# A change to a kernel

A Trainium2 kernel in raw Bass. Each change is traced through the code before it is run; then its result is given, and at the end why.

## The inputs

The reference program's inputs, by name, type and shape:

~~~text
x: float32 [32, 128, 128]
itok_B_0_8: int32 [32]
fside_Bx8_0: float32 [32, 8]
condB_sharedgateprob: float32 [32]
L0_cond_W1: float32 [10, 128, 32]
L0_cond_b1: float32 [10, 32]
L0_cond_W2: float32 [10, 32, 128]
L0_cond_b2: float32 [10, 128]
L0_cond_gamma: float32 [10, 128]
L0_cond_beta: float32 [10, 128]
L0_attn_W_in: float32 [4, 512, 128]
L0_attn_conv_w: float32 [4, 256, 4]
L0_attn_conv_b: float32 [4, 256]
L0_attn_W_x: float32 [4, 40, 256]
L0_attn_W_dt: float32 [4, 256, 8]
L0_attn_b_dt: float32 [4, 256]
L0_attn_A_log: float32 [4, 256, 16]
L0_attn_Dp: float32 [4, 256]
L0_attn_W_out: float32 [4, 128, 256]
L0_attn_ln_w: float32 [4, 128]
L0_attn_ln_b: float32 [4, 128]
L0_cond2_Wg: float32 [8, 128, 512]
L0_cond2_Wu: float32 [8, 128, 512]
L0_cond2_Wd: float32 [8, 512, 128]
L0_cond2_Sg: float32 [128, 512]
L0_cond2_Su: float32 [128, 512]
L0_cond2_Sd: float32 [512, 128]
L0_ffn_wg: float32 [128, 8]
L0_ffn_w_gate: float32 [8, 128, 512]
L0_ffn_w_down: float32 [8, 512, 128]
~~~

## The kernel

This version passes the check below. Parts that the changes do not touch are left out, as marked.

~~~python
import concourse.bass as bass
from concourse import mybir
from contextlib import ExitStack
NSEQ, T, D = 32, 128, 128
NL, DI, NS, NTAP = 4, 256, 16, 4
DTR = 8
NX = 2 * NS + DTR
G = 4
NG = NSEQ // G
TOK = G * T
NH = DI // 128
NIT = NL * NG
ADP, NLANG = 32, 10
NE, F, NF = 8, 512, 4
NE1 = NE + 1
CAP = 2 * NSEQ * T // NE
NSLOT = NE * CAP
NCH = CAP // 128
EPS = 1e-5
CR = 8
NDA, NHB, NGB, NDB = 4, 4, 4, 2
NK = NS // 2
NSTEP = NH * NK
NCK, CKS = 4, NS // 4
WUSE = 9
# ... lines 26 to 34 stand in the diff
ALU, ACT, AX = mybir.AluOpType, mybir.ActivationFunctionType, mybir.AxisListType
ds = bass.ds
def setup_phase(nc, A, K, M):
    ctx = ExitStack()
    with ctx:
        def sb(name, shape, dt=f32):
            return ctx.enter_context(nc.sbuf_tensor(name, shape, dt))
        def sem(name):
            return ctx.enter_context(nc.semaphore(name))
        NAB = 4
        ids = sb("ids", [1, NSEQ], i32)
        xg = [sb(f"xg{p}", [128, G, D]) for p in range(NAB)]
        w12 = [sb(f"ad_w12{p}", [128, G, ADP + D + 1]) for p in range(NAB)]
        gb = [sb(f"ad_gb{p}", [128, G, 2, D]) for p in range(NAB)]
        xT = sb("ad_xT", [128, TOK])
        hT = sb("ad_hT", [64, TOK])
        y = sb("ad_y", [128, G, D])
        nrm = sb("ad_nrm", [128, G, D])
        stats = sb("ad_stats", [128, G, 6])
        mv = sb("ad_mv", [128, G, 2])
        vare = sb("ad_vare", [128, G])
        rstd = sb("ad_rstd", [128, G])
        spare = sb("ad_spare", [128, 1])
        wraw = sb("wraw", [128, NL, DI])
        cwb = sb("cwb", [128, NL * NTAP * DI])
        taps = sb("taps", [128, NL, NTAP, DI])
        diags = sb("diags", [128, NL, NH, 128])
        psT = ctx.enter_context(nc.psum_tensor("ad_psT", [128, 512], f32))
        psH = ctx.enter_context(nc.psum_tensor("ad_psH", [128, 512], f32))
        psA = ctx.enter_context(nc.psum_tensor("ad_psA", [128, 512], f32))
        ids_ld, raw_ld, w_ld, moe_ld, ad_ld = sem("ids_ld"), sem("raw_ld"), sem("w_ld"), sem("moe_ld"), [sem(f"ad_ld{p}") for p in range(NAB)]
        cst, tapped, kept, xTd, xTc, hTd, hTc, summed = (sem(n) for n in ("cst", "tapped", "kept", "xTd", "xTc", "hTd", "hTc", "summed"))
        ysum, stat, var_ok, rstd_ok, normed, placed, pch, a_ok = (
            sem(n) for n in ("ysum", "stat", "var_ok", "rstd_ok", "normed", "placed", "pch", "a_ok"))
        NAD = 1 + 2 * G
        with nc.Block() as block:
            @block.sync
            def _(sp):
                sp.dma_start(ids[:, :], A["ids"]).then_inc(ids_ld, 16)
                sp.wait_ge(ids_ld, 16)
                sp.sem_inc(placed, CR)
                def load(j, p):
                    g = NAB * j + p
                    sp.wait_ge(placed, CR + g + 1 - NAB)
                    sp.dma_start(xg[p][:, :, :], A["x"][ds(g * G, G), :, :].rearrange("b t d -> t b d")).then_inc(ad_ld[p], 16)
                    for q in range(G):
                        lid = sp.value_load(ids[0:1, ds(g * G + q, 1)], min_val=0, max_val=NLANG - 1)
                        one = ds(lid, 1)
                        sp.dma_start(w12[p][:, q, :], A["W12"][one, :, :].rearrange("o h a -> (o h) a")).then_inc(ad_ld[p], 16)
                        sp.dma_start(gb[p][:, q, :, :], A["gb"][one, :, :].broadcast_to([128, 2, D])).then_inc(ad_ld[p], 16)
                with sp.Fori(0, NG // NAB) as j:
# ... lines 86 to 92 left out
            def _(act):
# ... lines 94 to 105 left out
                def adapter(j, p):
# ... lines 107 to 109 left out
                    act.activation(xT[:, :], psT[:, :], ACT.Copy).then_inc(xTc, 1)
# ... lines 111 to 115 left out
                with act.Fori(0, NG // NAB) as j:
# ... lines 117 to 120 left out
            def _(pool):
# ... lines 122 to 127 left out
                pool.sem_inc(rstd_ok, CR)
# ... lines 129 to 143 left out
                with pool.Fori(0, NG) as g:
                    pool.wait_ge(stat, CR + g + 1)
                    pool.tensor_tensor(vare[:, :], mv[:, :, 1], K["eps"][:, :], ALU.add).then_inc(var_ok, 1)
                    pool.wait_ge(var_ok, g + 1)
                    pool.tensor_tensor(rstd[:, :], vare[:, :], K["nhalf"][:, :], ALU.pow).then_inc(rstd_ok, 1)
            @block.tensor
            def _(pe):
# ... lines 151 to 171 left out
                with pe.Fori(0, NG // NAB) as j:
# ... lines 173 to 175 left out
            def _(dve):
# ... lines 177 to 182 left out
                dve.tensor_scalar(K["wbc"][:, NE, :], K["sgp"][:, :], -1.0, 1.0, ALU.mult, ALU.add).then_inc(a_ok, 1)
# ... lines 184 to 186 left out
                dve.tensor_copy(K["wbc"][:, NE, :], K["sgp"][:, :])
                def adapter(j, p):
                    g = NAB * j + p
                    dve.wait_ge(summed, CR + g + 1)
                    dve.tensor_tensor(y[:, :, :], xg[p][:, :, :], psA[:, :].rearrange("p (q d) -> p q d", q=G), ALU.add).then_inc(ysum, 1)
                    dve.wait_ge(ysum, CR + g + 1)
                    for q in range(G):
                        ins = dve.bn_stats(stats[:, q, :], y[:, q, :])
                    ins.then_inc(normed, 1)
                    dve.wait_ge(normed, CR + 2 * g + 1)
                    dve.memset(spare[:, :], 0.0)
                    for q in range(G):
                        ins = dve.bn_aggr(mv[:, q, :], stats[:, q, :])
                    ins.then_inc(stat, 1)
                    dve.wait_ge(stat, CR + g + 1)
                    for q in range(G):
                        ins = dve.scalar_tensor_tensor(out=nrm[:, q, :], in0=y[:, q, :], scalar=mv[:, q, 0:1], in1=gb[p][:, q, 0, :], op0=ALU.subtract, op1=ALU.mult)
                    ins.then_inc(normed, 1)
                    dve.wait_ge(normed, CR + 2 * g + 2)
                    dve.wait_ge(rstd_ok, CR + g + 1)
                    for q in range(G):
                        ins = dve.scalar_tensor_tensor(out=K["h_res"][:, ds(g * G + q, 1), :].rearrange("p o d -> p (o d)"), in0=nrm[:, q, :], scalar=rstd[:, q:q + 1], in1=gb[p][:, q, 1, :], op0=ALU.mult, op1=ALU.add)
                    ins.then_inc(placed, 1)
                with dve.Fori(0, NG // NAB) as j:
                    for p in range(NAB):
                        adapter(j, p)
def mamba_phase(nc, A, K, M):
    ctx = ExitStack()
    with ctx:
        def sb(name, shape, dt=f32):
            return ctx.enter_context(nc.sbuf_tensor(name, shape, dt))
        def sem(name):
            return ctx.enter_context(nc.semaphore(name))
        wo, par, negA, xnT = (M[n] for n in ("wo", "par", "negA", "xnT"))
        h_res, ident = K["h_res"], K["ident"]
        wcur = sb("wcur", [128, NTAP + 1, DI])
        wxcur = sb("wxcur", [128, NH, NX])
        wdcur = sb("wdcur", [64, DI])
        diag = [sb(f"diag{p}", [128, NH, 128]) for p in range(2)]
        parc = sb("parc", [128, 8])
        Acur = [sb(f"Acur{p}", [128, NH * NS]) for p in range(2)]
        stats = sb("stats", [128, G, 6])
        mv = sb("mv", [128, G, 2])
        vare = sb("vare", [128, G])
        rstd = sb("rstd", [128, G])
        negm = sb("negm", [128, G])
        nmr = sb("nmr", [128, G])
        spare = sb("spare", [128, 1])
        xc = sb("xc", [128, G, D])
# ... lines 236 to 241 stand in the diff
        yg = [sb(f"yg{p}", [128, NH, TOK]) for p in range(2)]
        Bt = sb("Bt", [128, NS, TOK])
        Ct = sb("Ct", [128, NS, TOK])
        dA = [sb(f"dA{b}", [128, 2, G, T]) for b in range(NDA)]
        hh = [sb(f"hh{b}", [128, 2, TOK]) for b in range(NHB)]
        gg = [sb(f"gg{b}", [128, 2, TOK]) for b in range(NGB)]
        dB = [ctx.enter_context(nc.psum_tensor(f"psdB{b}", [128, 2, TOK], f32)) for b in range(NDB)]
        psU = [ctx.enter_context(nc.psum_tensor(f"psU{c}", [128, TOK], f32)) for c in range(NH)]
# ... lines 250 to 258 stand in the diff
            body(0, 0, False, True)
            with eng.Fori(0, (NIT - 2) // 2) as j:
                body(2 * j + 1, 1, True, True)
                body(2 * j + 2, 0, True, True)
            body(NIT - 1, 1, True, False)
            last()
        def use(b, c):
            if isinstance(b, int) and b == NIT - 1:
                c -= OUTP
            if isinstance(b, int) and b <= 0:
                return CR + 1 + (WUSE - 1) * (b + 1) + c - (c > OUTP)
            return CR + WUSE * b + WUSE - 1 + c
        def at_least(eng, sm, v):
            if not (isinstance(v, int) and v <= CR):
                eng.wait_ge(sm, v)
        with nc.Block() as block:
            @block.sync
            def _(sp):
                def weights(t, p):
                    lay = ds(t // NG % NL, 1)
                    sp.dma_start(wcur[:, 0:NTAP, :], A["taps"][lay, :, :].rearrange("o m (k d) -> m (o k) d", k=NTAP)).then_inc(wcur_ld, 16)
                    sp.dma_start(wcur[:, NTAP, :], A["W_inT"][lay, :, DI:2 * DI].rearrange("o m d -> (o m) d")).then_inc(wcur_ld, 16)
                    sp.dma_start(wxcur[:, :, :], A["W_xT"][lay, :, :].rearrange("o (c p) r -> p (o c) r", p=128)).then_inc(wcur_ld, 16)
                    sp.dma_start(wdcur[32:32 + DTR, :], A["W_dtT"][lay, :, :].rearrange("o r d -> (o r) d")).then_inc(wcur_ld, 16)
                    sp.dma_start(diag[p][:, :, :], A["diags"][lay, :, :].rearrange("o p (c d) -> p (o c) d", c=NH)).then_inc(wcur_ld, 16)
                def keep_rows(t, p):
                    sp.wait_ge(wfree, use(t - 1, 5))
                    sp.dma_start(A["rows"][p], xd[0:2 * NS, :]).then_inc(kept_ok, 16)
                    sp.wait_ge(kept_ok, 16 * (t + 1))
                def spread(t, p, j):
                    n = NSTEP * (t - 1) + NK + (CKS // 2) * (j + 1)
                    for tile, at, ld, freed in ((Bt, 0, b_ld[j], dbu), (Ct, NS, c_ld[j], prod)):
                        if not (isinstance(t, int) and t == 0):
                            sp.wait_ge(freed, CR + n)
                        sp.dma_start(tile[:, CKS * j:CKS * (j + 1), :].rearrange("p s t -> p (s t)"),
                                     A["rows"][p, at + CKS * j:at + CKS * (j + 1), :].rearrange("s t -> (s t)").unsqueeze(0).broadcast_to([128, CKS * TOK])).then_inc(ld, 16)
                def first():
                    weights(0, 0)
                    keep_rows(0, 0)
                    for j in range(NCK):
                        spread(0, 0, j)
                    sp.wait_ge(wready, use(-1, 7 - 1) + 1)
                    weights(1, 1)
                def body(i, p, prev, more):
                    if not more:
                        return
                    keep_rows(i + 1, 1 - p)
                    for j in range(NCK):
                        if j == 2:
                            sp.wait_ge(wready, use(i, 6) + 1)
# ... lines 309 to 311 left out
                loop(sp, body, first, lambda: sp.wait_ge(wcur_ld, 80 * (NIT + 1)))
            @block.tensor
            def _(pe):
                for sm in (wready, red, skipped):
                    pe.sem_inc(sm, CR)
                def work(b, c):
                    at_least(pe, wfree, use(b, c))
                def skip(i, p, c):
                    at_least(pe, ycopied, CR + NH * i + c)
                    pe.matmul(psY[:, :], lhsT=diag[p][:, c, :], rhs=u[p][:, c, :], start=True, stop=False).then_inc(skipped, 1)
                def sum_states(n, k):
                    pe.wait_ge(prod, CR + n + 1)
# ... lines 324 to 326 left out
                def out_projection(b, p):
                    pe.wait_ge(ygated, CR + NH * b)
                    if isinstance(b, int):
                        pe.wait_ge(wfree, use(b, OUTP) - 1)
                    else:
                        work(b, OUTP)
                    for q in range(G):
                        for c in range(NH):
                            ins = pe.matmul(psW[:, q * T:(q + 1) * T], lhsT=yg[p][:, c, q * T:(q + 1) * T],
                                            rhs=wo[:, ds((b - 1) // NG * NH + c, 1), :].rearrange("p o m -> p (o m)"), start=(c == 0), stop=(c == NH - 1))
                    ins.then_inc(wready, 1)
                def transposes(t):
                    pe.wait_ge(centred, CR + t + 1)
                    work(t - 2, 8)
                    for q in range(G):
                        ins = pe.transpose(psW[:, q * T:(q + 1) * T], xc[:, q, :], ident[:, :])
                    ins.then_inc(wready, 1)
                def pre(t, what, p):
                    b, c = t - 1, int(what[-1] == "1")
                    if what in ("x0", "x1"):
# ... lines 347 to 349 left out
                        for k in range(NTAP):
                            ins = pe.matmul(psW[:, :], lhsT=wcur[:, k, c * 128:(c + 1) * 128], rhs=xnT[:, :, k:k + T], start=(k == 0), stop=(k == NTAP - 1))
                        ins.then_inc(wready, 1)
                    if what in ("z0", "z1"):
                        work(b, 2 + c)
                        pe.matmul(psW[:, :], lhsT=wcur[:, NTAP, c * 128:(c + 1) * 128], rhs=xnT[:, :, NTAP - 1:NTAP - 1 + T], start=True, stop=True).then_inc(wready, 1)
                    if what == "bcdt":
                        work(b, 4)
                        pe.wait_ge(silu_ok, CR + t + 1)
                        for c in range(NH):
                            ins = pe.matmul(psW[0:NX, :], lhsT=wxcur[:, c, :], rhs=u[p][:, c, :], start=(c == 0), stop=(c == NH - 1))
                        ins.then_inc(wready, 1)
                    if what in ("dt0", "dt1"):
                        work(b, 5 + c)
                        pe.matmul(psW[:, :], lhsT=wdcur[32:32 + DTR, c * 128:(c + 1) * 128], rhs=xd[32:32 + DTR, :], start=True, stop=True).then_inc(wready, 1)
# ... lines 365 to 370 left out
                def body(i, p, prev, more):
                    for k in range(NSTEP):
# ... lines 373 to 375 left out
                        for what in PE_AT.get(k, ()):
                            if more:
                                pre(i + 1, what, 1 - p)
                            if prev and what == "out":
# ... lines 380 to 382 left out
                def last():
                    pe.wait_ge(ygated, CR + NH * NIT)
                    pe.wait_ge(wfree, use(NIT - 1, OUTP + 1) - 1)
                    for q in range(G):
                        for c in range(NH):
                            ins = pe.matmul(psW[:, q * T:(q + 1) * T], lhsT=yg[1][:, c, q * T:(q + 1) * T], rhs=wo[:, (NL - 1) * NH + c, :], start=(c == 0), stop=(c == NH - 1))
                    ins.then_inc(wready, 1)
                loop(pe, body, first, last)
            @block.scalar
            def _(act):
                for sm in (par_ok, soft_ok, exp_ok, ln_ok, da, wfree, silu_ok, centred, placed, ycopied):
                    act.sem_inc(sm, CR)
                def centre(t):
                    act.wait_ge(rstd_ok, CR + t + 1)
                    at_least(act, wready, use(t - 3, 8) + 1)
                    for q in range(G):
                        ins = act.activation(xc[:, q, :], h_res[:, ds(t % NG * G + q, 1), :].rearrange("p o d -> p (o d)"), ACT.Identity, scale=rstd[:, q:q + 1], bias=nmr[:, q:q + 1])
                    ins.then_inc(centred, 1)
                def pre(t, what, p):
                    b, c = t - 1, int(what[-1] == "1")
                    if what == "params":
                        lay = ds(t // NG, 1)
                        if not (isinstance(t, int) and t == 0):
                            act.wait_ge(wfree, use(t - 2, 7))
                        at_least(act, da, CR + NSTEP * (t - 1))
                        act.activation(parc[:, :], par[:, lay, :].rearrange("p o v -> p (o v)"), ACT.Copy)
                        act.activation(Acur[p][:, :], negA[:, lay, :].rearrange("p o v -> p (o v)"), ACT.Copy).then_inc(par_ok, 1)
                        act.wait_ge(par_ok, CR + t + 1)
                    if what == "norm":
                        act.wait_ge(wready, use(t - 2, 8) + 1)
                        act.activation(xnT[:, :, NTAP - 1:NTAP - 1 + T], psW[:, :].rearrange("p (q t) -> p q t", q=G), ACT.Identity,
                                       scale=parc[:, 0:1], bias=parc[:, 1:2]).then_inc(wfree, 1)
                    if what in ("x0", "x1"):
                        act.wait_ge(wready, use(b, c) + 1)
                        if c == 0:
                            at_least(act, skipped, CR + NH * (t - 1))
                            at_least(act, dtu_ok, CR + t)
                        act.activation(u[p][:, c, :], psW[:, :], ACT.Identity, bias=parc[:, 2 + c:3 + c]).then_inc(wfree, 1)
                    if what in ("z0", "z1"):
                        act.wait_ge(wready, use(b, 2 + c) + 1)
                        at_least(act, ygated, CR + NH * (t - 1))
                        act.activation(sz[p][:, c, :], psW[:, :], ACT.Copy).then_inc(wfree, 1)
                    if what == "silu":
                        act.wait_ge(wfree, use(b, 4))
                        act.activation(u[p][:, :, :], u[p][:, :, :], ACT.Silu).then_inc(silu_ok, 1)
                        act.activation(sz[p][:, :, :], sz[p][:, :, :], ACT.Silu)
                        act.preload_act_table_set(LNEXP)
                    if what == "bcdt":
                        act.wait_ge(wready, use(b, 4) + 1)
                        at_least(act, kept_ok, 16 * t)
                        act.activation(xd[0:NX, :], psW[0:NX, :], ACT.Copy).then_inc(wfree, 1)
                    if what in ("dt0", "dt1"):
                        act.wait_ge(wready, use(b, 5 + c) + 1)
                        at_least(act, dt_ok, CR + t)
                        act.activation(dt[p][:, c, :, :].rearrange("p q t -> p (q t)"), psW[:, :], ACT.Relu, bias=parc[:, 4 + c:5 + c])
                        act.activation(soft[:, c, :], psW[:, :], ACT.Abs, bias=parc[:, 4 + c:5 + c]).then_inc(wfree, 1)
                    if what == "softplus":
                        flat = soft[:, :, :].rearrange("p c t -> p (c t)")
                        act.wait_ge(wfree, use(b, 7))
                        act.activation(flat, flat, ACT.Exp, scale=-1.0).then_inc(exp_ok, 1)
                        act.wait_ge(exp_ok, CR + t + 1)
                        act.activation(flat, flat, ACT.Ln, bias=1.0).then_inc(ln_ok, 1)
                def place_dtu(t, c):
                    act.wait_ge(dtu_ok, CR + t + 1)
                    at_least(act, dbu, CR + NSTEP * (t - 1) + NK * (c + 1))
                    act.activation(psU[c][:, :], dtu[:, c, :], ACT.Copy).then_inc(placed, 1)
                def copy_sums(i, p, c):
                    act.wait_ge(red, CR + NSTEP * i + NK * (c + 1))
# ... lines 451 to 456 stand in the diff
                        act.wait_ge(dt_ok, CR + i + 1)
                    at_least(act, scan, CR + n + 1 - NDA)
                    c = k // NK
                    for j in range(2):
                        s = c * NS + 2 * (k % NK) + j
                        ins = act.activation(dA[k % NDA][:, j, :, 1:T], dt[p][:, c, :, 1:T], ACT.Exp, scale=Acur[p][:, s:s + 1])
                    ins.then_inc(da, 1)
                def first():
                    centre(0)
                    for k in sorted(ACT_AT):
                        for what in ACT_AT[k]:
                            pre(0, what, 0)
                    centre(1)
                    place_dtu(0, 0)
                def body(i, p, prev, more):
                    for k in range(NSTEP):
                        for what in ACT_AT.get(k, ()):
                            if more:
                                pre(i + 1, what, 1 - p)
                            if more and what == "centre":
                                centre(i + 2)
                            if more and what == "dtu0":
# ... lines 479 to 484 stand in the diff
                                copy_sums(i - 1, 1 - p, 1)
                        decay(i, p, k)
                loop(act, body, first, lambda: copy_sums(NIT - 1, 1, 1))
            @block.vector
            def _(dve):
                for sm in (dbu, scan, stat, moments):
                    dve.sem_inc(sm, CR)
                for b in range(NDA):
                    ins = dve.memset(dA[b][:, :, :, 0:1], 0.0)
                ins.then_inc(zeroed, 1)
                dve.wait_ge(zeroed, 1)
                def input_term(i, k):
                    n, c, s = NSTEP * i + k, k // NK, 2 * (k % NK)
                    if s == 0:
                        dve.wait_ge(placed, CR + NH * i + c + 1)
                    if c == 0 and s % CKS == 0:
                        dve.wait_ge(b_ld[s // CKS], 16 * (i + 1))
                    at_least(dve, scan, CR + n + 1 - NDB)
                    dve.tensor_tensor(dB[k % NDB][:, :, :], psU[c][:, :].unsqueeze(1).broadcast_to([128, 2, TOK]), Bt[:, s:s + 2, :], ALU.mult).then_inc(dbu, 1)
                def scan_step(n, k):
                    dve.wait_ge(da, CR + n + 1)
                    dve.wait_ge(dbu, CR + n + 1)
                    at_least(dve, prod, CR + n + 1 - NHB)
                    dve.tensor_tensor_scan(out=hh[k % NHB][:, :, :].rearrange("p c t -> p (c t)"), data0=dA[k % NDA][:, :, :, :].rearrange("p c q t -> p (c q t)"),
# ... lines 509 to 515 stand in the diff
                    dve.wait_ge(stat, CR + t + 1)
                    at_least(dve, centred, CR + t)
                    dve.memset(spare[:, :], 0.0)
# ... lines 519 to 548 stand in the diff
                    at_least(pool, centred, CR + t)
                    pool.tensor_tensor(vare[:, :], mv[:, :, 1], K["eps"][:, :], ALU.add)
                    pool.tensor_scalar(negm[:, :], mv[:, :, 0], -1.0, None, ALU.mult).then_inc(rs1, 1)
                    pool.wait_ge(rs1, t + 1)
                    pool.tensor_tensor(rstd[:, :], vare[:, :], K["nhalf"][:, :], ALU.pow).then_inc(rs2, 1)
                    pool.wait_ge(rs2, t + 1)
                    pool.tensor_tensor(nmr[:, :], negm[:, :], rstd[:, :], ALU.mult).then_inc(rstd_ok, 1)
                def time_step(t, p):
                    pool.wait_ge(ln_ok, CR + t + 1)
                    flat = dt[p][:, :, :, :].rearrange("p c q t -> p (c q t)")
                    pool.tensor_tensor(flat, flat, soft[:, :, :].rearrange("p c t -> p (c t)"), ALU.add).then_inc(dt_ok, 1)
                def time_input(t, p):
                    pool.wait_ge(dt_ok, CR + t + 1)
# ... lines 562 to 567 stand in the diff
                def first():
                    deviation(0)
                    deviation(1)
                    time_step(0, 0)
                    time_input(0, 0)
                def body(i, p, prev, more):
                    for k in range(NSTEP):
                        n, c, s = NSTEP * i + k, k // NK, 2 * (k % NK)
                        pool.wait_ge(scan, CR + n + 1)
                        if c == 0 and s % CKS == 0:
                            pool.wait_ge(c_ld[s // CKS], 16 * (i + 1))
                        at_least(pool, red, CR + n + 1 - NGB)
                        pool.tensor_tensor(gg[k % NGB][:, :, :], hh[k % NHB][:, :, :], Ct[:, s:s + 2, :], ALU.mult).then_inc(prod, 1)
                        for what in POOL_AT.get(k, ()):
                            if what == "gate1" and prev:
# ... lines 583 to 588 stand in the diff
                                time_step(i + 1, 1 - p)
                            if more and what == "dtu":
                                time_input(i + 1, 1 - p)
                loop(pool, body, first, lambda: gate(NIT - 1, 1, 1))
def dense_phase(nc, A, K, x1_sb):
    ctx = ExitStack()
    with ctx:
        def sb(name, shape, dt=f32):
            return ctx.enter_context(nc.sbuf_tensor(name, shape, dt))
        def sem(name):
            return ctx.enter_context(nc.semaphore("d_" + name))
        NST = NE1 * NF
        NXW, NSG, NAC = 3, 3, 3
        DLAG = 2
        wbc, h_res, ident = K["wbc"], K["h_res"], K["ident"]
        wgu = sb("wgu", [128, NE1, 2, F])
        wdn = sb("wdn", [128, NE1, NF, D])
        xin = [sb(f"xin{p}", [128, G, D]) for p in range(2)]
        x1g = sb("x1g", [128, G, D])
        x1T = [sb(f"x1T{p}", [128, G, T]) for p in range(2)]
        xw = [sb(f"xw{b}", [128, G, T]) for b in range(NXW)]
        sg = [sb(f"sg{b}", [128, TOK]) for b in range(NSG)]
        ac = [sb(f"ac{b}", [128, TOK]) for b in range(NAC)]
        cT = sb("cT", [128, TOK])
        zrow = sb("zrow", [128, NSLOT * D // 128 // 8])
        bank = [ctx.enter_context(nc.psum_tensor(f"d_bank{b}", [128, 512], f32)) for b in range(8)]
        psG, psU, psD, psT, psM = bank[0:2], bank[2:4], bank[4], bank[5], bank[6:8]
        names = "x_ld0 x_ld1 zero zeroed x1 trans xT scaled gated upped silued acted summed sum_ok logits tokens log_ok tok_ok".split()
        Q = {n: sem(n) for n in names}
        w_ld = [sem(f"w_ld{e}") for e in range(NE1)]
        wgu_ld = [sem(f"wgu_ld{e}") for e in range(NE1)]
        zero, zeroed, x1_ok, trans, xT_ok, scaled, gated, upped, silued, acted, summed, sum_ok, logits, tokens, log_ok, tok_ok = (
            Q[n] for n in ("zero zeroed x1 trans xT scaled gated upped silued acted summed sum_ok logits tokens log_ok tok_ok").split())
        x_ld = [Q["x_ld0"], Q["x_ld1"]]
        def at_least(eng, sm, v):
            if not (isinstance(v, int) and v <= CR):
                eng.wait_ge(sm, v)
        def loop(eng, first, body, last):
            first()
            body(0, 0, False, True)
            with eng.Fori(0, NG // 2 - 1) as j:
                body(2 * j + 1, 1, True, True)
                body(2 * j + 2, 0, True, True)
            body(NG - 1, 1, True, False)
            last(NG - 1)
        with nc.Block() as block:
            @block.sync
            def _(sp):
                def load_x(j, p):
                    at_least(sp, x1_ok, CR + 2 * j + p - 1)
                    sp.dma_start(xin[p][:, :, :], A["x"][ds((2 * j + p) * G, G), :, :].rearrange("b t d -> t b d")).then_inc(x_ld[p], 16)
# ... lines 640 to 645 left out
                with sp.Fori(1, NG // 2) as j:
# ... lines 647 to 649 left out
                for c in range(8):
                    sp.dma_start(A["disp"].rearrange("(c p n) d -> c p (n d)", c=8, p=128)[c], zrow[:, :]).then_inc(zeroed, 16)
                sp.wait_ge(zeroed, 16 * 8)
            @block.gpsimd
            def _(pool):
                pool.sem_inc(scaled, CR)
                pool.memset(zrow[:, :], 0.0).then_inc(zero, 1)
                def body(g, p):
                    for e in range(NE1):
# ... lines 659 to 661 left out
                        at_least(pool, upped, CR + NF * (m - NXW) + NF)
                        pool.tensor_tensor(xw[(NE1 * p + e) % NXW][:, :, :], x1T[p][:, :, :],
                                           wbc[:, e, ds(G * g, G)].unsqueeze(2).broadcast_to([128, G, T]), ALU.mult).then_inc(scaled, 1)
                body(0, 0)
                body(1, 1)
                with pool.Fori(1, NG // 2) as j:
# ... lines 668 to 670 left out
            def _(pe):
                for sm in (trans, gated, upped, summed, logits, tokens):
                    pe.sem_inc(sm, CR)
                def transpose_x(g):
                    pe.wait_ge(x1_ok, CR + g + 1)
                    at_least(pe, xT_ok, CR + g)
# ... lines 677 to 679 left out
                def down(g, p, r):
                    n = NST * g + r
                    if r == 0:
                        at_least(pe, sum_ok, CR + g)
                    if isinstance(g, int) and g == 0 and r % NF == 0:
# ... lines 685 to 688 left out
                def post(g):
                    pe.wait_ge(sum_ok, CR + g + 1)
                    at_least(pe, log_ok, CR + g)
# ... lines 692 to 694 left out
                    at_least(pe, tok_ok, CR + g)
# ... lines 696 to 698 left out
                def body(g, p, prev, more):
                    for r in range(NST):
# ... lines 701 to 704 left out
                        if isinstance(g, int) and g == 0 and f == 0:
                            pe.wait_ge(wgu_ld[e], 32)
                        at_least(pe, silued, CR + n - 1)
# ... lines 708 to 710 left out
                        at_least(pe, acted, CR + n - 1)
# ... lines 712 to 716 left out
                        if prev and r == DLAG + 1:
# ... lines 718 to 724 left out
            def _(act):
                for sm in (xT_ok, silued, sum_ok, tok_ok):
                    act.sem_inc(sm, CR)
                def copy_x(g, p):
                    act.wait_ge(trans, CR + g + 1)
                    at_least(act, upped, CR + NST * (g - 1))
                    act.activation(x1T[p][:, :, :].rearrange("p q t -> p (q t)"), psT[:, :], ACT.Copy).then_inc(xT_ok, 1)
                def tokens_out(g):
                    act.wait_ge(tokens, CR + g + 1)
                    act.activation(h_res[:, ds(g * G, G), :].rearrange("p q d -> p (q d)"), psM[1][:, :], ACT.Copy).then_inc(tok_ok, 1)
                def body(g, p, prev, more):
                    for r in range(NST):
                        n = NST * g + r
                        if prev and r == 8:
                            tokens_out(g - 1)
                        act.wait_ge(gated, CR + n + 1)
                        at_least(act, acted, CR + n + 1 - NSG)
# ... lines 742 to 745 left out
                    at_least(act, tokens, CR + g)
                    act.activation(cT[:, :], psD[:, :], ACT.Copy).then_inc(sum_ok, 1)
                loop(act, lambda: copy_x(0, 0), body, tokens_out)
            @block.vector
            def _(dve):
                for sm in (x1_ok, acted, log_ok):
                    dve.sem_inc(sm, CR)
                def residual(g, p):
                    at_least(dve, trans, CR + g)
                    dve.wait_ge(x_ld[p], 16 * (g // 2 + 1) if isinstance(g, int) else 8 * (g - p + 2))
                    dve.tensor_tensor(x1g[:, :, :], xin[p][:, :, :], h_res[:, ds(g * G, G), :], ALU.add)
                    dve.tensor_tensor(x1_sb[:, ds(g * G, G), :], xin[p][:, :, :], h_res[:, ds(g * G, G), :], ALU.add).then_inc(x1_ok, 1)
                def logits_out(g):
                    dve.wait_ge(logits, CR + g + 1)
                    dve.tensor_copy(K["lg"][:, ds(g * G, G), :].rearrange("p q e -> p (q e)"), psM[0][:, 0:G * NE]).then_inc(log_ok, 1)
                def body(g, p, prev, more):
                    for r in range(NST):
                        n = NST * g + r
                        if more and r == 4:
                            residual(g + 1, 1 - p)
                        if prev and r == 8:
# ... lines 767 to 769 left out
                        at_least(dve, summed, CR + n + 1 - NAC)
                        dve.tensor_tensor(ac[r % NAC][:, :], sg[r % NSG][:, :], psU[r % 2][:, :], ALU.mult).then_inc(acted, 1)
                loop(dve, lambda: residual(0, 0), body, logits_out)
def router_phase(nc, A, K):
    ctx = ExitStack()
    with ctx:
        def sb(name, shape, dt=f32):
            return ctx.enter_context(nc.sbuf_tensor(name, shape, dt))
        all_e = [128, NSEQ, NE]
        lg = K["lg"]
        gates, m1, m2, l2, tmp, score, pos, tot, cum = (sb("r_" + n, all_e) for n in "gates m1 m2 l2 tmp score pos tot cum".split())
        mx, den, g1, g2, s1, s2, b1, b2, keep = (sb("r_" + n, [128, NSEQ]) for n in "mx den g1 g2 s1 s2 b1 b2 keep".split())
# ... lines 782 to 789 left out
        made, chain, expd, masked, counted, slots, pch = (ctx.enter_context(nc.semaphore("r_" + n)) for n in "made chain expd masked counted slots pch".split())
# ... lines 791 to 794 left out
        with nc.Block() as block:
            @block.gpsimd
            def _(pool):
# ... lines 798 to 811 left out
                for b in range(NSEQ):
                    pool.indirect_dma_start(A["disp"], bass.IndirectOffsetOnAxis(ap=K["scatter"][0][:, b:b + 1], axis=0),
                                            K["h_res"][:, b, :], None, bounds_check=NSLOT - 1, oob_is_err=False).then_inc(K["scattered"], 16)
# ... lines 815 to 829 left out
            def _(dve):
# ... lines 831 to 845 left out
                def place(c, m):
                    dve.wait_ge(counted, 2 * c + 1)
                    link(dve.tensor_copy(tot[:, :, :].rearrange("p b e -> p (b e)"), psS[:, 0:NSEQ * NE]))
                    for e in range(NE):
                        start = 0.0 if c == 0 else s2[:, e:e + 1]
                        ins = dve.tensor_tensor_scan(out=cum[:, :, e], data0=one_t[:, :], data1=tot[:, :, e], initial=start, op0=ALU.mult, op1=ALU.add)
# ... lines 852 to 855 left out
                    dve.tensor_tensor(pos[:, :, :], pos[:, :, :], psP[:, 0:NSEQ * NE].rearrange("p (b e) -> p b e", e=NE), ALU.add).then_inc(counted, 1)
                    dve.wait_ge(counted, 2 * c + 2)
                    tt(tmp[:, :, :], pos[:, :, :], m[:, :, :], ALU.mult)
                    reduced(s1[:, :], tmp[:, :, :], ALU.add)
                    tt(tmp[:, :, :], m[:, :, :], over_t(base), ALU.mult)
                    reduced(b1[:, :], tmp[:, :, :], ALU.add)
                    link(dve.tensor_scalar(kept[c][:, :], s1[:, :], float(CAP), None, ALU.is_lt))
                    link(dve.scalar_tensor_tensor(out=b1[:, :], in0=s1[:, :], scalar=float(CAP - 1), in1=b1[:, :], op0=ALU.min, op1=ALU.add))
                    link(dve.tensor_scalar(b2[:, :], kept[c][:, :], -FAR, FAR, ALU.mult, ALU.add))
                    tt(b2[:, :], b1[:, :], b2[:, :], ALU.add)
# ... lines 866 to 872 left out
                reduced(den[:, :], gates[:, :, :], ALU.add)
# ... lines 874 to 878 left out
                dve.tensor_tensor(l2[:, :, :], l2[:, :, :], lg[:, :, :], ALU.add).then_inc(masked, 1)
# ... lines 880 to 884 left out
                reduced(g1[:, :], tmp[:, :, :], ALU.add)
                dve.tensor_tensor(tmp[:, :, :], gates[:, :, :], m2[:, :, :], ALU.mult).then_inc(masked, 1)
                dve.wait_ge(masked, 3)
                reduced(g2[:, :], tmp[:, :, :], ALU.add)
                tt(den[:, :], g1[:, :], g2[:, :], ALU.add)
# ... lines 890 to 896 left out
def sparse_phase(nc, A, K, x1_sb, out):
    ctx = ExitStack()
    with ctx:
        def sb(name, shape, dt=f32):
            return ctx.enter_context(nc.sbuf_tensor(name, shape, dt))
# ... lines 902 to 917 left out
        trans, copied, upped, gelud, downed, evac, stored = (sem(n) for n in "trans copied upped gelud downed evac stored".split())
# ... lines 919 to 922 left out
        def at_least(eng, sm, v):
            if not (isinstance(v, int) and v <= CR):
                eng.wait_ge(sm, v)
# ... lines 926 to 929 left out
        with nc.Block() as block:
            @block.sync
            def _(sp):
                sp.sem_inc(stored, 16)
                def load(e, p):
                    at_least(sp, evac, CR + NHT * (e - 1))
                    sp.dma_start(wg[p][:, :], A["w_gate"][ds(e, 1), :, :].rearrange("o d f -> (o d) f")).then_inc(w_ld[p], 16)
                    sp.dma_start(wd[p][:, :, :], A["w_down"][ds(e, 1), :, :].rearrange("o (t p) d -> p (o t) d", p=128)).then_inc(w_ld[p], 16)
                    if isinstance(e, int) and e == 0:
                        sp.wait_ge(K["scattered"], 16 * 2 * NSEQ)
                    sp.dma_start(dx[p][:, :, :], disp[ds(e * CAP, CAP), :].rearrange("(c p) d -> p c d", p=128)).then_inc(x_ld[p], 16)
                def store(e, p):
                    sp.wait_ge(evac, CR + NHT * (e + 1))
                    sp.dma_start(eo[ds(e * CAP, CAP), :].rearrange("(c p) d -> p c d", p=128), eos[p][:, :, :]).then_inc(stored, 16)
# ... lines 944 to 958 left out
            def _(pool):
                for b in range(NSEQ):
                    pool.indirect_dma_start(disp, bass.IndirectOffsetOnAxis(ap=K["scatter"][1][:, b:b + 1], axis=0),
                                            K["h_res"][:, b, :], None, bounds_check=NSLOT - 1, oob_is_err=False).then_inc(K["scattered"], 16)
# ... lines 963 to 970 left out
            def _(pe):
                for sm in (trans, upped, downed):
                    pe.sem_inc(sm, CR)
                def up(e, p, j, c):
# ... lines 975 to 978 left out
                    at_least(pe, copied, CR + h - 1)
# ... lines 980 to 983 left out
                    for f in range(NF):
                        at_least(pe, gelud, CR + NF * (h - 1) + f + 1)
                        pe.matmul(psH[f][:, :], lhsT=wg[p][:, f * 128:(f + 1) * 128], rhs=dT[c][:, :], start=True, stop=True).then_inc(upped, 1)
                def down(e, p, c):
                    h = NHT * e + c
                    pe.wait_ge(gelud, CR + NF * (h + 1))
                    at_least(pe, evac, CR + h - 1)
# ... lines 991 to 1001 left out
            def _(act):
                act.sem_inc(gelud, CR)
                def body(e, p, j):
                    for c in range(NHT):
                        h = NHT * e + c
                        at_least(act, downed, CR + h - 1)
# ... lines 1008 to 1012 left out
            def _(dve):
                dve.sem_inc(copied, CR)
                dve.sem_inc(evac, CR)
                def body(e, p, j):
                    for c in range(NHT):
                        h = NHT * e + c
                        dve.wait_ge(trans, CR + h + 1)
                        at_least(dve, upped, CR + NF * (h - 1))
# ... lines 1021 to 1027 left out
                for b in range(NSEQ):
                    dve.wait_ge(gat[b % NO], 32 * (b // NO + 1))
                    dve.scalar_tensor_tensor(out=part[b % NO][:, :], in0=got[0][b % NO][:, :], scalar=K["w1"][:, b:b + 1], in1=x1_sb[:, b, :], op0=ALU.mult, op1=ALU.add).then_inc(partd, 1)
# ... lines 1031 to 1033 left out
                    dve.scalar_tensor_tensor(out=fin[b % NO][:, :], in0=got[1][b % NO][:, :], scalar=K["w2"][:, b:b + 1], in1=part[b % NO][:, :], op0=ALU.mult, op1=ALU.add).then_inc(find, 1)
def mega(nc, A, out):
    ctx = ExitStack()
    with ctx:
        def sb(c, name, shape, dt=f32):
            return c.enter_context(nc.sbuf_tensor(name, shape, dt))
        K = {
            "h_res": sb(ctx, "h_res", [128, NSEQ, D]),
# ... lines 1042 to 1068 left out
def kernel(**inputs):
# ... lines 1070 to 1100 left out
    A["rows"] = nc.dram_tensor("rows", (2, 2 * NS, TOK), f32, kind="Internal").ap()
# ... lines 1102 to 1105 left out
~~~

## The check

Each version is built for the chip and then run in the instruction-level simulator with its race detector on. The run must end, and the outputs must be finite and agree with the reference within bounds. A version can fail by a data race, a semaphore race, a deadlock, NaN or inf, wrong values, a read of memory that it has not written, or a refusal by the build. The simulator fills memory that was never written with NaN and refuses most reads of bytes that still belong to an earlier tile.

## Change 1, to the kernel above

~~~diff
--- before.py
+++ after.py
@@ -26,9 +26,9 @@
 OUTP = 7
 PE_AT = {0: ["x0"], 1: ["x1"], 2: ["z0", "z1"], 5: ["bcdt"], 6: ["dt0", "dt1"], 8: ["out"], 13: ["transposes"]}
 ACT_AT = {1: ["params", "dtu1"], 2: ["norm"], 3: ["sums1"], 5: ["x0"], 6: ["x1"], 7: ["z0", "z1"], 8: ["silu"], 10: ["bcdt"], 11: ["dt0", "dt1"],
-          12: ["softplus", "sums0"], 13: ["centre"], 15: ["dtu0"]}
-DVE_AT = {6: ["moments"], 14: ["residual"]}
-POOL_AT = {3: ["gate1"], 6: ["rstd"], 10: ["dt"], 11: ["dtu"], 12: ["gate0"]}
+          12: ["softplus", "sums0"], 13: ["centre"], 14: ["added"], 15: ["dtu0"]}
+DVE_AT = {6: ["moments"]}
+POOL_AT = {3: ["gate1"], 6: ["rstd"], 10: ["dt"], 11: ["dtu"], 12: ["gate0"], 13: ["residual"]}
 LNEXP = "natural_log_exp_and_others"
 FAR = 65536.0
 f32, bf16, i32, u32 = mybir.dt.float32, mybir.dt.bfloat16, mybir.dt.int32, mybir.dt.uint32
@@ -236,6 +236,7 @@
         u = [sb(f"u{p}", [128, NH, TOK]) for p in range(2)]
         sz = [sb(f"sz{p}", [128, NH, TOK]) for p in range(2)]
         dt = [sb(f"dt{p}", [128, NH, G, T]) for p in range(2)]
+        delta = sb("delta", [128, TOK])
         soft = sb("soft", [128, NH, TOK])
         dtu = sb("dtu", [128, NH, TOK])
         xd = sb("xd", [64, TOK])
@@ -250,9 +251,9 @@
         psY = ctx.enter_context(nc.psum_tensor("psY", [128, TOK], f32))
         psW = ctx.enter_context(nc.psum_tensor("psW", [128, TOK], f32))
         (wcur_ld, wready, wfree, dbu, da, scan, prod, red, stat, moments, rs1, rs2, rstd_ok, centred, skipped, par_ok, kept_ok,
-         soft_ok, exp_ok, ln_ok, dt_ok, dtu_ok, placed, silu_ok, ycopied, ygated, zeroed) = (
+         soft_ok, exp_ok, ln_ok, dt_ok, dtu_ok, placed, silu_ok, ycopied, ygated, delta_ok, res_ok, zeroed) = (
             sem("m_" + n) for n in ("wcur_ld wready wfree dbu da scan prod red stat moments rs1 rs2 rstd_ok centred skipped par_ok kept_ok "
-                                    "soft_ok exp_ok ln_ok dt_ok dtu_ok placed silu_ok ycopied ygated zeroed").split())
+                                    "soft_ok exp_ok ln_ok dt_ok dtu_ok placed silu_ok ycopied ygated delta_ok res_ok zeroed").split())
         b_ld, c_ld = ([sem(f"m_{n}_ld{j}") for j in range(NCK)] for n in "bc")
         def loop(eng, body, first, last):
             first()
@@ -451,6 +452,10 @@
                     if not (isinstance(i, int) and i == 0):
                         act.wait_ge(wready, use(i - 1, OUTP) + 1)
                     act.activation(yg[p][:, c, :], psY[:, :], ACT.Copy).then_inc(ycopied, 1)
+                def added(b):
+                    act.wait_ge(wready, use(b, OUTP) + 1)
+                    at_least(act, res_ok, CR + b - 1)
+                    act.activation(delta[:, :], psW[:, :], ACT.Copy).then_inc(wfree, 1)
                 def decay(i, p, k):
                     n = NSTEP * i + k
                     if k == 0:
@@ -479,6 +484,8 @@
                                 place_dtu(i + 1, 0)
                             if what == "dtu1":
                                 place_dtu(i, 1)
+                            if prev and what == "added":
+                                added(i)
                             if what == "sums0":
                                 copy_sums(i, p, 0)
                             if prev and what == "sums1":
@@ -509,7 +516,8 @@
                                            data1=dB[k % NDB][:, :, :].rearrange("p c t -> p (c t)"), initial=0.0, op0=ALU.mult, op1=ALU.add).then_inc(scan, 1)
                 def statistics(t):
                     g = t % NG
-                    at_least(dve, wfree, use(t - 2, 0))
+                    at_least(dve, res_ok, CR + t - 7)
+                    at_least(dve, moments, CR + t)
                     for q in range(G):
                         ins = dve.bn_stats(stats[:, q, :], h_res[:, ds(g * G + q, 1), :].rearrange("p o d -> p (o d)"))
                     ins.then_inc(stat, 1)
@@ -519,30 +527,25 @@
                     for q in range(G):
                         ins = dve.bn_aggr(mv[:, q, :], stats[:, q, :])
                     ins.then_inc(moments, 1)
-                def residual(b):
-                    dve.wait_ge(wready, use(b, OUTP) + 1)
-                    at = ds((b - 1) % NG * G, G)
-                    dve.tensor_tensor(h_res[:, at, :], h_res[:, at, :], psW[:, :].rearrange("p (q d) -> p q d", q=G), ALU.add).then_inc(wfree, 1)
                 def first():
                     for t in range(2):
                         statistics(t)
                 def body(i, p, prev, more):
                     for k in range(NSTEP):
                         for what in DVE_AT.get(k, ()):
-                            if what == "residual" and prev:
-                                residual(i)
                             if what == "moments" and more:
                                 statistics(i + 2)
                         input_term(i, k)
                         scan_step(NSTEP * i + k, k)
                 def last():
                     dve.wait_ge(wready, use(NIT - 1, OUTP + 1) + 1)
+                    dve.wait_ge(res_ok, CR + NIT - 1)
                     at = slice((NG - 1) * G, NG * G)
                     dve.tensor_tensor(h_res[:, at, :], h_res[:, at, :], psW[:, :].rearrange("p (q d) -> p q d", q=G), ALU.add)
                 loop(dve, body, first, last)
             @block.gpsimd
             def _(pool):
-                for sm in (prod, rstd_ok, dt_ok, dtu_ok, ygated):
+                for sm in (prod, rstd_ok, dt_ok, dtu_ok, ygated, res_ok):
                     pool.sem_inc(sm, CR)
                 def deviation(t):
                     pool.wait_ge(moments, CR + t + 1)
@@ -562,6 +565,10 @@
                     at_least(pool, placed, CR + NH * t)
                     pool.tensor_tensor(dtu[:, :, :].rearrange("p c t -> p (c t)"), dt[p][:, :, :, :].rearrange("p c q t -> p (c q t)"),
                                        u[p][:, :, :].rearrange("p c t -> p (c t)"), ALU.mult).then_inc(dtu_ok, 1)
+                def residual(b):
+                    pool.wait_ge(wfree, use(b, OUTP) + 1)
+                    at = ds((b - 1) % NG * G, G)
+                    pool.tensor_tensor(h_res[:, at, :], h_res[:, at, :], delta[:, :].rearrange("p (q d) -> p q d", q=G), ALU.add).then_inc(res_ok, 1)
                 def gate(i, p, c):
                     pool.wait_ge(ycopied, CR + NH * i + c + 1)
                     pool.tensor_tensor(yg[p][:, c, :], yg[p][:, c, :], sz[p][:, c, :], ALU.mult).then_inc(ygated, 1)
@@ -583,6 +590,8 @@
                                 gate(i - 1, 1 - p, 1)
                             if what == "gate0":
                                 gate(i, p, 0)
+                            if what == "residual" and prev:
+                                residual(i)
                             if more and what == "rstd":
                                 deviation(i + 2)
                             if more and what == "dt":
~~~

### Trace

1. Hunks in order.
- Tables: ACT_AT gains `14: ["added"]`; "residual" leaves DVE_AT (k=14) and enters POOL_AT at k=13.
- Buffers: `delta` is a new SBUF tensor, [128, 512] fp32, 2 KiB per partition.
- Semaphores: `delta_ok` and `res_ok` are added.
- ACT: `added(b)` waits on wready and res_ok, copies psW to delta and increments wfree. The body calls it under `prev`.
- DVE: `statistics` drops its wfree wait for waits on res_ok and moments. `residual` is removed. `last` gains a wait on res_ok.
- Pool: it initialises res_ok to CR. The new `residual(b)` waits on wfree, adds delta into h_res and increments res_ok. The body calls it under `prev`.

2. Tables and operands. Does an engine touch a memory it cannot? `residual` reads h_res and delta, both SBUF, and writes h_res in SBUF. The Trainium skill's PSUM page says GpSimd can never access PSUM, and here psW is read by ScalarE (`act.activation(delta[:, :], psW[:, :], ACT.Copy)`), which may. The view "p (q d)" of 512 columns gives G=4 by D=128, matching `h_res[:, at, :]`. The operands are legal. `delta_ok` is never used, which is harmless. The growth is 2 KiB and the full total cannot be formed, since M and K stand partly in omitted lines.

3. delta, writer and reader. Can added(b) overwrite delta while residual(b-1) still reads it? The writer waits `at_least(act, res_ok, CR + b - 1)`. residual(1) brings res_ok to CR+1, and residual(b) to CR+b. For b=2 the wait is CR+1, so residual(1) has finished. For b=1 the wait is CR, met by the initial increment. That direction is ordered. The first read of delta depends on the wfree wait, which needs the count in step 6.

4. h_res. statistics(t) reads slot t%8, last written by the residual with b-1 = t-8, so b = t-7. The wait `at_least(dve, res_ok, CR + t - 7)` names exactly that one. For t=8, b=1: res_ok CR+1. centre(t) on ACT reads the same slot after `rstd_ok`, which follows moments, which follows that statistics, so it is ordered through DVE and Pool. In the other direction, residual(b) writes slot (b-1)%8 after out(b), whose inputs descend from centre(b-1) through xc, the transposes and norm. The earlier readers are finished.

5. Waits lost with the old `wfree` wait of statistics. stats is rewritten by bn_stats while an earlier bn_aggr may read it: the new `at_least(dve, moments, CR + t)` requires t earlier aggregations, so that closes. mv is rewritten by bn_aggr after `at_least(dve, centred, CR + t)`, which implies deviation(t-1) has read mv, because centre waits rstd_ok. Both hold for t=1 in `first`: moments CR+1 comes from statistics(0), and centred CR+1 from centre(0).

6. wfree, by counting. `wfree` starts at CR=8. Its printed increments are now all on ACT: norm, x0, x1, z0, z1, bcdt, dt0, dt1 for each item t, and added for each b with prev. In body i the ACT order is norm(i+1) at k=2, then the seven others, then added(i) at k=14.
- First trip, i=0: `first` gives 8 increments for t=0, body 0 gives 8 for t=1, and there is no added. Total CR+16.
- i=1: 8 more for t=2 give CR+24, and added(1) gives CR+25. Pool waits `use(b, OUTP) + 1` = CR + 9·1 + 8 + 7 + 1 = CR+25. Met.
- Middle, b=10: items 0 to 11 give 96, added 1 to 10 give 10, total CR+106. The wait is CR + 90 + 16 = CR+106. Met exactly, and only after added(10).

So the read of delta is ordered in the loop.

7. The last trip, body(31, 1, True, False). Here `more` is False, so ACT runs none of `pre(i + 1, ...)`; norm(32) does not occur. `prev` is True, so added(31) runs. Counting wfree: items 0 to 31 give 8·32 = 256, added 1 to 31 give 31, total CR+287. On Pool, `if what == "residual" and prev: residual(i)` runs residual(31), which waits `use(31, OUTP) + 1`. In `use`, b is the int NIT-1, so `c -= OUTP` gives c=0, and the return is CR + 9·31 + 8 + 0 = CR+287. The wait is therefore for CR+288.

Can anything supply one more wfree increment? `last` on DVE does not increment wfree, and ACT's last is copy_sums, whose printed increment is ycopied.

8. Is the mismatch real, or does the counting convention hide a term? wready counts a PE use of psW that ACT never frees: transposes for t=32 are issued in iteration 30, but their norm would fall in iteration 31. The printed code allows for this: out_projection uses `pe.wait_ge(wfree, use(b, OUTP) - 1)` for an int b, and PE's last uses `use(NIT - 1, OUTP + 1) - 1` = CR+287, exactly the final total in step 7. So wready reaches use(31,7)+1 = CR+288 after out(31) and added(31) does proceed, while wfree stays one lower. The new Pool wait has no -1 for this int case. Omitted PE and sync lines are not seen to touch wfree, and an extra one would upset the equalities in step 6.

9. Consequence. Pool stops in iteration 31 at k=13, after prod for k=13. res_ok stays at CR+30. DVE `last` waits `res_ok, CR + NIT - 1` = CR+31, never met. At k=14 and 15 Pool issues no gg, so PE sum_states waits on prod, and ACT's final copy_sums waits on red. No engine can release Pool.

10. Could an earlier trip stall first? In a middle trip Pool waits at k=13 for added at ACT k=14. added needs out(i), issued at PE k=8, which needs gate1 at Pool k=3. ACT before it needs centre at k=13, fed by Pool's deviation at k=6. decay(13) needs the scan of step 9, already passed. None of these needs Pool beyond k=13. PE transposes at k=13 wait for added's wfree, and added does not wait for transposes. The loop proceeds until i=31.

11. psW collisions. added reads psW after wready for out, and PE's next write waits for `work(t - 2, 8)`, i.e. wfree after added. In iteration 31, PE's last waits CR+287, which includes added(31). No race is seen there.

12. Weighing. Buffer and bank orderings hold. The single fault is certain on every schedule: Pool's residual(31) waits for wfree CR+288 against a maximum of CR+287. The forecast is a hang in the last mamba iteration.

Verdict before the run: it deadlocks (chance of passing: 3 in 100).

### Result

The version deadlocked.

~~~text
DeadlockException: Deadlock detected!
simulate(): machine quiescent with 22 timeline(s) still parked — deadlock:
  The program has branches, so an instruction said to be still to come may never run.
  Core 0: PL is stuck at I-3601 (TensorTensor, kernel.py:571): m_wfree (Sem127) is 295 and must be >= 296. Everything found on this core that adds to it has run; ACT I-2482 (Activation, kernel.py:458) is the last in program order.
  Core 0: SP is stuck at I-3622 (EventSemaphore, just before kernel.py:648): barrier_Pool_Activation_PE_DVE_SP_release (Sem97) is 0 and must be >= 1. PL I-3625 (EventSemaphore, just before kernel.py:665) would add 4, but comes 9 instructions after I-3601, where PL is stuck; 3 more instructions would add to it.
  Core 0: PE is stuck at I-1790 (Matmult, kernel.py:326): m_prod (Sem131) is 518 and must be >= 519. PL I-3604 (TensorTensor, kernel.py:587) would add 1, but comes 2 instructions after I-3601, where PL is stuck; 1 more instruction would add to it.
  Core 0: DVE is stuck at I-3157 (E
~~~

## Trying a fix

Steps 7 and 8 found this: PL waits at line 571 for `m_wfree` 296 (CR+288), but only 295 (CR+287) arrives. The DVE line is cut. The repair must lower only the int wait in Pool's `residual` by one, because `use` also serves correct waits.

~~~diff
--- before.py
+++ after.py
@@ -567,5 +567,5 @@
                                        u[p][:, :, :].rearrange("p c t -> p (c t)"), ALU.mult).then_inc(dtu_ok, 1)
                 def residual(b):
-                    pool.wait_ge(wfree, use(b, OUTP) + 1)
+                    pool.wait_ge(wfree, use(b, OUTP) + (0 if isinstance(b, int) else 1))
                     at = ds((b - 1) % NG * G, G)
                     pool.tensor_tensor(h_res[:, at, :], h_res[:, at, :], delta[:, :].rearrange("p (q d) -> p q d", q=G), ALU.add).then_inc(res_ok, 1)
~~~

The int case is only b = NIT-1, so Pool now waits for CR+287, which only `added(31)` completes. That orders the read of `delta` and lets `res_ok` reach CR+31 for DVE's `last`. Looped trips keep their wait. No memory and no increment is added. The remaining risk is a race or a wrong value that the hang hid; the other `wfree` waits and the `h_res` slots recount correctly, so a pass is likely. Chance of passing: 90 in 100.

The patched version passed the check.

The run confirms that the wait for CR+287 at b = 31 ends the deadlock and that no race or wrong value was hidden behind it; the patched version was not run on a chip. The patch cures the fault: the wait still counts `added(31)`, and the looped trips are untouched. It gives up no overlap and no part of the change. The printed code shows no other wait that needs mending, though the forecast's recount of "the other `wfree` waits" rests partly on left-out PE lines.

## Why change 1 failed

A wait may ask only for a count that its own semaphore reaches. `wready` also counts the transposes for t = 32, while `wfree` never counts their norm, because `if more` removes it from the last body. After that point the same `use` value needs one less on `wfree` than on `wready`.

Before the change, DVE's `residual` waited on `wready`, where `use(b, OUTP) + 1` is right on every trip.

The code's arithmetic decides the case. A chip would hang as well: the Trainium skill's page on debugging hangs lists unsatisfiable semaphore waits as a cause.

The trace in hindsight. The forecast was right, and step 7 decided it. Step 8 found why, from the `- 1` in the int case of `out_projection` and in PE's `last`.

Step 8's view that unseen PE and sync lines leave `wfree` alone rested on left-out lines, and the total in the message settles it. The pass of the patched version bears out steps 3, 4, 5 and 11 for the simulator; for a chip they remain not run.

To carry over. When work moves to another engine and its wait moves from a "ready" to a "free" semaphore, count both to the last iteration by hand. Each produce whose consumer never increments the "free" semaphore leaves that semaphore one lower for every wait after it.
